# A change to a kernel

A Trainium2 kernel in raw Bass. Each change is traced through the code before it is run; then its result is given, and at the end why.

## The inputs

From the reference program:

~~~python
kernel_name = 'mk_audio_tower_d1_tok_audfeat512_r4_056e57'
~~~

The reference program's inputs, by name, type and shape:

~~~text
x: float32 [64, 64, 7]
L0_tok_W: float32 [128, 4680]
L0_tok_b: float32 [128]
L0_attn_w_qkv: float32 [1536, 128]
L0_attn_u_qkv: float32 [128]
L0_attn_sigma_qkv: float32 []
L0_attn_w_out: float32 [128, 512]
L0_attn_b_out: float32 [128]
L0_attn_u_out: float32 [512]
L0_attn_sigma_out: float32 []
L0_attn_temperature: float32 []
L0_ffn_gate_w: float32 [8, 128]
L0_ffn_w1: float32 [8, 512, 128]
L0_ffn_w2: float32 [8, 128, 512]
L0_ffn_w3: float32 [8, 512, 128]
L0_ffn_sw1: float32 [512, 128]
L0_ffn_sw2: float32 [128, 512]
~~~

## The kernel

This version passes the check below. Parts that the changes do not touch are left out, as marked.

~~~python
from contextlib import ExitStack
import concourse.bass as bass
from concourse import mybir
F32 = mybir.dt.float32
F32R = mybir.dt.float32r
BF16 = mybir.dt.bfloat16
I32 = mybir.dt.int32
U32 = mybir.dt.uint32
ALU = mybir.AluOpType
ACT = mybir.ActivationFunctionType
AX = mybir.AxisListType.X
P = 128
SEQS, LEN, CHANNELS = 64, 64, 8
TILES = SEQS * LEN // P
DIM = 128
HEADS, HEAD_DIM = 8, 64
PAIRS = HEADS // 2
INNER = HEADS * HEAD_DIM
EXPERTS, HIDDEN = 8, 512
HC = HIDDEN // P
SORTED = TILES + EXPERTS - 1
ROW = DIM + 1
C2 = CHANNELS * CHANNELS
C3 = C2 * CHANNELS
LOW = 1 + CHANNELS + C2
UC = C3 // P
EPS = 1e-5
NO_TOKEN = 1 << 20
GROUP = 4
GROUPS = TILES // GROUP
FILL = SORTED // 3
SMALL_STEPS, NORM_STEPS, ROUTE_STEPS = 15, 11, 21
SQUARED_STEP = 7
def spread(ap, axis, shape):
    return ap.unsqueeze(axis).to_broadcast(shape)
def build(nc, x_next, x_prev, w_low, w_high, tok_b, wqkv_t, wqkv, u_qkv, wout_t, wout, u_out, b_out,
          scalars, gate_t, w13_t, w2_t, sw1_t, sw2_t, square, mask_c, steps, out):
    with ExitStack() as ctx:
        def sb(name, shape, dt=F32):
            return ctx.enter_context(nc.sbuf_tensor(name, shape, dt))
        def sem(name):
            return ctx.enter_context(nc.semaphore(name))
# ... lines 43 to 46 left out
        w13 = sb("w13", [P, EXPERTS, 2 * HIDDEN])
# ... lines 48 to 54 stand in the diff
                yield flat[:, at:at + size]
                at += size
        in_c = TILES * CHANNELS
        whigh_in, wqkvT_in, wqkv_sb, wlow_in = parts(
            w13[:].rearrange("p e n -> p (e n)"), UC * CHANNELS * DIM, 3 * INNER, 3 * INNER, CHANNELS * DIM)
# ... lines 60 to 67 stand in the diff
        fill = fill.rearrange("p (t r) -> p t r", r=ROW)
        t3, t4 = (t.rearrange("p (t c) -> p t c", c=CHANNELS) for t in (t3, t4))
        uq = sb("uq", [P, 1])
        woutT = sb("woutT", [P, PAIRS, DIM])
        uo = sb("uo", [P, PAIRS])
        bout = sb("bout", [P, DIM])
# ... lines 74 to 84 stand in the diff
        rev_expert = stepc[:, 0:EXPERTS]
        tile_edges = stepc[:, EXPERTS:EXPERTS + TILES]
        tile_index = stepc[:, EXPERTS + TILES:]
        v = sb("v", [P, TILES, CHANNELS])
        vh = sb("vh", [P, TILES, CHANNELS])
        levels = sb("levels", [P, TILES * (LOW + C2)])
# ... lines 91 to 98 stand in the diff
        utl = sb("utl", [P, UC, P], F32R)
        lowth = sb("lowth", [LOW, P], F32R)
        lowtl = sb("lowtl", [LOW, P], F32R)
        z = sb("z", [P, CHANNELS, DIM])
# ... lines 103 to 122 stand in the diff
        powers = sb("powers", [P, 2])
        scrap = sb("scrap", [P, 1])
        x2t = sb("x2t", [P, P])
        x2n = sb("x2n", [P, DIM])
        logits = sb("logits", [P, TILES, EXPERTS])
# ... lines 128 to 131 left out
        fac = sb("fac", [P, 8])
        def taker(*hosts):
            parts = [[t, 0] for t in hosts]
            def take(*shape):
                size = 1
                for n in shape:
                    size *= n
                for part in parts:
                    flat, at = part
                    if at + size <= flat.shape[1]:
                        part[1] = at + size
                        ap = flat[:, at:at + size]
                        names = "abcd"[:len(shape)]
                        if len(shape) == 1:
                            return ap
                        return ap.rearrange(f"p ({' '.join(names)}) -> p {' '.join(names)}",
# ... lines 148 to 161 stand in the diff
        best = sb("best", [P, 2, TILES])
        tot = late(EXPERTS, TILES)
# ... lines 164 to 168 left out
        pos_f = late(TILES)
        pos = sb("pos", [P, TILES], U32)
# ... lines 171 to 183 stand in the diff
        ids = sb("ids", [P, SORTED], U32)
        rowsT = late(2, P)
        act = late_wide(2, HIDDEN)
# ... lines 187 to 196 stand in the diff
        filled, fill_sent = sem("fill_written"), sem("fill_sent")
        consts_cast = sem("consts_cast")
# ... lines 199 to 220 stand in the diff
        rooted = [sem("ln1_rooted"), sem("ln2_rooted")]
        powers_set = sem("powers_set")
# ... lines 223 to 229 stand in the diff
        out_sent = [sem(f"out_sent{n}") for n in range(GROUPS)]
# ... lines 231 to 239 left out
        def _(sp):
# ... lines 241 to 250 left out
            sp.dma_start(woutT[:], wout_t).then_inc(ld_att, 16)
            sp.dma_start(bout[:], b_out).then_inc(ld_att, 16)
            sp.dma_start(gateT[:], gate_t).then_inc(ld_att, 16)
            sp.dma_start(wqkv_sb, wqkv).then_inc(ld_sn, 16)
            sp.dma_start(wout_sb, wout).then_inc(ld_sn, 16)
            sp.dma_start(uq[:], u_qkv).then_inc(ld_sn, 16)
# ... lines 257 to 270 stand in the diff
                sp.dma_start(x2T_dram[:, bass.ds(t * P, P)], x2t[:]).then_inc(x2T_sent, 16)
# ... lines 272 to 304 left out
        def _(pool):
# ... lines 306 to 314 stand in the diff
            def level3(s, first=False):
                if not first:
                    pool.wait_ge(u4_psum, s)
                shape = [P, 1, C2, CHANNELS]
# ... lines 319 to 374 stand in the diff
            pool.wait_ge(x2_kept, TILES)
# ... lines 376 to 391 left out
        def _(a):
            A = nc.scalar
            for c in range(UC):
                a.wait_ge(ld_sig[c], 16)
# ... lines 396 to 408 stand in the diff
                A.copy(low_tile[:], low[:, bass.ds(s, 1), :].rearrange("p o a -> p (o a)")).then_inc(low_ready, 1)
            def features_hi(s):
                a.wait_ge(u4_psum, s + 1)
                A.copy(uth[:].rearrange("p c t -> p (c t)"), B[0][:]).then_inc(u4_hi, 1)
# ... lines 413 to 419 stand in the diff
                    a.wait_ge(x2T_sent, 16 * t)
                A.copy(x2t[:], B[4][:, 0:P]).then_inc(x2T_sb, 1)
            def keep_x2(t):
# ... lines 423 to 469 stand in the diff
            with a.Fori(2, TILES - 3) as i:
                iteration(i, True, True)
# ... lines 472 to 476 left out
            def x_group_hi(g, k, first=False):
                if not first:
# ... lines 479 to 494 stand in the diff
# ... lines 495 to 527 left out
        def _(d):
# ... lines 529 to 555 left out
            for n in range(TILES // per):
                s2 = B[2 + n][:].rearrange("p (t c) -> p t c", c=C2)
                ts = slice(n * per, (n + 1) * per)
                for into in (low[:, ts, 1 + CHANNELS:LOW], g3[:, ts, :]):
# ... lines 560 to 567 stand in the diff
                return V.tensor_tensor(out_, x_, hi.bitcast(F32), ALU.subtract).then_inc(done, 1)
            for c in range(UC):
                d.wait_ge(w_hi, c + 1)
# ... lines 571 to 578 stand in the diff
# ... lines 579 to 582 left out
            d.wait_ge(norm_mm, 1)
# ... lines 584 to 604 left out
            def one(ap):
                return ap.rearrange("p o c -> p (o c)")
            def carry():
                V.tensor_copy(scrap[:], ones[:, 0:1])
            def layer_norm(n, done, t, src, dst):
# ... lines 610 to 614 left out
                V.tensor_scalar(rstd[:, n, 0:1], meanvar[:, n, 1:2], EPS, None, ALU.add).then_inc(done, 1)
                d.wait_ge(rooted[n], t + 1)
                return V.tensor_scalar(dst, src, meanvar[:, n, 0:1], rstd[:, n, 1:2], ALU.subtract, ALU.mult)
            def weigh(s, half, first=False):
# ... lines 619 to 625 stand in the diff
            def tile_h(t):
                return one(h[:, bass.ds(t, 1), :])
            def first_norm(t):
                d.wait_ge(h_psum, t + 1)
                V.tensor_tensor(tile_h(t), B[3][:, P:P + DIM], tokb[:], ALU.add).then_inc(h_read, 1)
                d.wait_ge(h_read, t + 1)
                carry()
# ... lines 633 to 646 stand in the diff
                    .then_inc(h2_done, 1)
            def second_norm(t, first=False):
                if not first:
                    d.wait_ge(x2_kept, t)
                    d.wait_ge(x2T_psum, t)
                d.wait_ge(h2_done, t + 1)
                carry()
# ... lines 654 to 692 stand in the diff
# ... lines 693 to 695 left out
            x_lo(0)
# ... lines 697 to 714 stand in the diff
                remainder(xgl[k], xg_in[:, k, :], xgh[:, k, :], xg_lo)
# ... lines 716 to 755 left out
            rstep(V.tensor_tensor(upt[:], spread(end_t, 1, se), spread(tile_index, 2, se), ALU.is_le))
# ... lines 757 to 785 stand in the diff
                d.wait_ge(rows_in[k], (j - k) * 8 + 16)
                V.tensor_copy(ids[:, bass.ds(j, 1)], rows[:, k, DIM:ROW].bitcast(U32)).then_inc(id_kept, 1)
            def gate(j, k):
                d.wait_ge(silu_done, j + 1)
                V.tensor_tensor(hid[:, k, :], act[:, k, :], B[2 + 2 * k][:], ALU.mult).then_inc(hid_done, 1)
# ... lines 791 to 808 left out
        def _(pe):
            T = nc.tensor
            def mm(out_, lhsT, rhs, start=True, stop=True):
                return T.matmul(out_, lhsT, rhs, start=start, stop=stop)
            def col(c, n=P):
                return slice(c * n, (c + 1) * n)
            pe.wait_ge(ld_c, 64)
            pe.wait_ge(small, 1)
            mm(B[1][:, 0:TILES * CHANNELS], before, v[:].rearrange("p t c -> p (t c)")).then_inc(s1_psum, 1)
            pe.wait_ge(small, 3)
            per = 512 // C2
            for n in range(TILES // per):
                last = mm(B[2 + n][:], before, e2[:, n * per:(n + 1) * per, :].rearrange("p t c -> p (t c)"))
# ... lines 822 to 827 stand in the diff
            for c in range(PAIRS):
                last = mm(B[6][:, nq:nq + 1], woutT[:, c, :], uo[:, c:c + 1], c == 0, c == PAIRS - 1)
            last.then_inc(norm_mm, 1)
# ... lines 831 to 833 left out
            for c in range(PAIRS):
                last = mm(B[7][:, 1 + c:2 + c], wout_sb[:, col(c)], wu[:, nq:nq + 1])
            last.then_inc(norm_mm, 1)
            pe.wait_ge(norm_step, 4)
# ... lines 838 to 848 stand in the diff
            def project(s, lo, hi, first=False):
                if lo == 0:
                    if not first:
                        pe.wait_ge(z_sb, 2 * s - 1)
                    pe.wait_ge(u4_hi, 2 * s + 2)
                    pe.wait_ge(u4_lo, 2 * s + 2)
                for n in range(lo, hi):
                    half_, c = divmod(n, UC + 1)
                    bank, cols = B[1 + half_][:], col(half_, 512)
                    if c < UC:
                        uh, ul, wh_, wl_ = uth[:, c, :], utl[:, c, :], whigh[:, 0, c, cols], whigh[:, 1, c, cols]
                    else:
                        uh, ul, wh_, wl_ = lowth[:], lowtl[:], wlow[:, 0, cols], wlow[:, 1, cols]
                    mm(bank, uh, wh_, c == 0, False)
                    mm(bank, uh, wl_, False, False)
                    last = mm(bank, ul, wh_, False, c == UC)
# ... lines 865 to 878 stand in the diff
                return mm(out_, lhs[1], rhs[0], False, True)
            def x2_columns(t):
                pe.wait_ge(x2_ready, t + 1)
# ... lines 882 to 977 stand in the diff
            features(2, 1)
# ... lines 979 to 983 left out
            iteration(TILES - 1, False, False, False)
# ... lines 985 to 991 stand in the diff
                    if not first:
                        pe.wait_ge(gelu_done, g * HC + (c + 1 - HC))
# ... lines 994 to 1008 stand in the diff
            mm(B[6][:, 0:TILES * EXPERTS], below, oh[:].rearrange("p t e -> p (t e)"))
            mm(B[7][:, 0:TILES * EXPERTS], ones, oh[:].rearrange("p t e -> p (t e)")).then_inc(rank_psum, 1)
# ... lines 1011 to 1101 left out
    same = n[:, None] // LEN == n[None, :] // LEN
# ... lines 1103 to 1138 left out
~~~

## The check

Each version is built for the chip and then run in the instruction-level simulator with its race detector on. The run must end, and the outputs must be finite and agree with the reference within bounds. A version can fail by a data race, a semaphore race, a deadlock, NaN or inf, wrong values, a read of memory that it has not written, or a refusal by the build. The simulator fills memory that was never written with NaN and refuses most reads of bytes that still belong to an earlier tile. The race detector takes semaphore waits and drains, with what follows from them, as order. Queue order serves between TensorE's matmuls and transposes, except in the row-tile case below; on another engine it does not order a compute instruction's write after an earlier compute instruction's read, whatever the distance. It also counts as data races, when nothing orders them, two engines on one PSUM bank and 32-partition quadrant, reads included; two matmuls from different row tiles of one tiling mode into one bank and quadrant; and two Pool instructions in which different Q7 cores both read or both write the same 16 partitions, the cores being counted from each operand's start partition. A wait on an engine's compute instruction covers its earlier compute instructions. Most reads of SBUF or PSUM bytes last written under another tensor's name are refused, padding included.

## Change 1, to the kernel above

~~~diff
--- before.py
+++ after.py
@@ -48,7 +48,8 @@
         whigh = sb("whigh", [P, 2, UC, CHANNELS * DIM], F32R)
         wlow = sb("wlow", [LOW, 2, CHANNELS * DIM], F32R)
         tokb = sb("tokb", [P, DIM])
-        wqkvT = sb("wqkvT", [P, 2, 3 * INNER], F32R)
+        qkw = sb("qkw", [P, HEADS, DIM])
+        vow = sb("vow", [P, 2, HEADS * DIM], F32R)
         def parts(flat, *sizes):
             at = 0
             for size in sizes:
@@ -60,8 +61,8 @@
         whigh_in = whigh_in.rearrange("p (c n) -> p c n", c=UC)
         wqkv_sb = wqkv_sb.rearrange("p (c d) -> p c d", d=DIM)
         wlow_in = wlow_in[0:LOW, :]
-        e2, xn_in, xp_in, wout_sb, sw1_in, sw2_in = parts(
-            h[:].rearrange("p t d -> p (t d)"), TILES * C2, in_c, in_c, INNER, HIDDEN, HIDDEN)
+        e2, xn_in, xp_in, wout_sb, sw1_in = parts(
+            h[:].rearrange("p t d -> p (t d)"), TILES * C2, in_c, in_c, INNER, HIDDEN)
         e2 = e2.rearrange("p (t a) -> p t a", a=C2)
         xn_in, xp_in = (t.rearrange("p (t c) -> p t c", c=CHANNELS) for t in (xn_in, xp_in))
         fill, t3, t4 = parts(x2[:].rearrange("p t r -> p (t r)"), FILL * ROW, in_c, in_c)
@@ -74,11 +75,9 @@
         scal = sb("scal", [P, 3])
         gateT = sb("gateT", [P, EXPERTS])
         sw1 = sb("sw1", [P, 2, HIDDEN], F32R)
-        sw2 = sb("sw2", [P, 2, HC, DIM], F32R)
+        sw2 = sb("sw2", [P, HC, DIM])
         sq = sb("sq", [P, 5, P])
         ident, before, upto, below, ones = (sq[:, n, :] for n in range(5))
-        before_r = sb("before_r", [P, P], F32R)
-        upto_r = sb("upto_r", [P, P], F32R)
         ident_b = sb("ident_b", [P, P], BF16)
         mask = sb("mask", [P, C3], BF16)
         stepc = sb("stepc", [P, EXPERTS + TILES + SORTED])
@@ -91,8 +90,6 @@
         low = levels[:, 0:TILES * LOW].rearrange("p (t a) -> p t a", a=LOW)
         g3 = levels[:, TILES * LOW:].rearrange("p (t a) -> p t a", a=C2)
         e3 = sb("e3", [P, C3])
-        e3h = sb("e3h", [P, C3], F32R)
-        e3l = sb("e3l", [P, C3], F32R)
         g4 = sb("g4", [P, C3])
         low_tile = sb("low_tile", [P, LOW])
         uth = sb("uth", [P, UC, P], F32R)
@@ -103,20 +100,16 @@
         maskf = z[:].rearrange("p c d -> p (c d)")[:, 0:C3]
         z4 = sb("z4", [P, 4, DIM])
         z1 = sb("z1", [P, DIM])
-        z1h = sb("z1h", [P, DIM], F32R)
-        z1l = sb("z1l", [P, DIM], F32R)
         xn = sb("xn", [P, DIM])
+        xT = sb("xT", [P, P])
         xTh = sb("xTh", [P, P], F32R)
         xTl = sb("xTl", [P, P], F32R)
-        qz = sb("qz", [P, PAIRS, 2, 2, LEN])
-        kT = sb("kT", [P, PAIRS, P])
-        vv = sb("vv", [P, HEADS, HEAD_DIM + 1])
+        xqk = sb("xqk", [P, PAIRS, 2, 2, LEN])
+        xvo = sb("xvo", [P, HEADS, DIM])
         rowmax = sb("rowmax", [P, HEADS])
         prob = sb("prob", [P, HEADS, LEN])
-        rinv = sb("rinv", [P, HEADS])
+        rinv = sb("rinv", [P, 2, HEADS])
         pz = sb("pz", [P, PAIRS, 2, 2, LEN])
-        on = sb("on", [P, HEADS, HEAD_DIM])
-        oT = sb("oT", [P, PAIRS, P])
         stats = sb("stats", [P, 2, 6])
         meanvar = sb("meanvar", [P, 2, 2])
         rstd = sb("rstd", [P, 2, 2])
@@ -148,14 +141,12 @@
                                             **dict(zip(names, shape)))
                 raise AssertionError("no room")
             return take
-        def flat4(t):
-            return t[:].rearrange("p a b c d -> p (a b c d)")
         tail = sb("tail", [P, 2 * HIDDEN])[:]
-        late = taker(levels[:, EXPERTS * HC * DIM:], e3[:], g4[:], vv[:].rearrange("p a b -> p (a b)"),
-                     on[:].rearrange("p a b -> p (a b)"), oT[:].rearrange("p a b -> p (a b)"),
-                     kT[:].rearrange("p a b -> p (a b)"), prob[:].rearrange("p a b -> p (a b)"),
-                     z4[:].rearrange("p a b -> p (a b)"))
-        late_wide = taker(z[:].rearrange("p c d -> p (c d)"), flat4(qz), flat4(pz), tail)
+        late = taker(levels[:, EXPERTS * HC * DIM:], e3[:], g4[:], xvo[:].rearrange("p a b -> p (a b)"),
+                     prob[:].rearrange("p a b -> p (a b)"), z4[:].rearrange("p a b -> p (a b)"))
+        wide = (z[:].rearrange("p c d -> p (c d)"), xqk[:].rearrange("p a b c d -> p (a b c d)"),
+                pz[:].rearrange("p a b c d -> p (a b c d)"), tail)
+        late_wide = taker(*wide)
         w2 = levels[:, 0:EXPERTS * HC * DIM].rearrange("p (e c d) -> p e c d", e=EXPERTS, c=HC)
         oh = late(TILES, EXPERTS)
         pick = late(TILES, EXPERTS)
@@ -171,13 +162,10 @@
         upt = late(SORTED, EXPERTS)
         exp_f = late(SORTED)
         exp_i = sb("exp_i", [P, SORTED], I32)
-        wh = whigh[:].rearrange("p s c n -> p (s c n)")
-        half = HC * GROUP * P
-        ghh = [wh[:, (2 * k) * half:(2 * k + 1) * half].rearrange("p (c t) -> p c t", c=HC) for k in range(2)]
-        ghl = [wh[:, (2 * k + 1) * half:(2 * k + 2) * half].rearrange("p (c t) -> p c t", c=HC) for k in range(2)]
-        gelu = late_wide(2, GROUP * P)
+        gelu_take = taker(*wide)
+        gelu = [[gelu_take(GROUP * P) for c in range(HC)] for k in range(2)]
         xg_in = sb("xg_in", [P, 2, GROUP * P])
-        late_r = taker(wqkvT[:].rearrange("p s n -> p (s n)"))
+        late_r = taker(vow[:].rearrange("p s n -> p (s n)"))
         xgh = late_r(2, GROUP * P)
         xgl = [late_r(GROUP * P), uth[:].rearrange("p c t -> p (c t)")]
         rows = late(2, ROW)
@@ -187,10 +175,7 @@
         hid = late_wide(2, HIDDEN)
         hidT = late_wide(2, HC, P)
         y = late(2, DIM)
-        b56 = ctx.enter_context(nc.psum_tensor("bank56", [P, 2, 512], F32))
-        B = {n: ctx.enter_context(nc.psum_tensor(f"bank{n}", [P, 512], F32)) for n in (0, 1, 2, 3, 4, 7)}
-        B[5], B[6] = b56[:, 0, :], b56[:, 1, :]
-        heads_out = b56[:, :, 0:4 * (HEAD_DIM + 1)].rearrange("p b (h e) -> p b h e", h=4)
+        B = [ctx.enter_context(nc.psum_tensor(f"bank{n}", [P, 512], F32)) for n in range(8)]
         ld_x, ld_c, ld_sn, ld_att, ld_ffn, ld_sw = (
             sem(f"loaded_{n}") for n in ("x", "const", "norms", "attention", "experts", "shared"))
         ld_sig = [sem(f"loaded_signature{c}") for c in range(UC + 1)]
@@ -199,22 +184,21 @@
         pads_zeroed = sem("pads_zeroed")
         ids_written = sem("ids_written")
         w_hi, w_lo = sem("signature_weights_hi"), sem("signature_weights_lo")
-        q_hi, q_lo = sem("qkv_weights_hi"), sem("qkv_weights_lo")
+        ww_psum, ww_hi, ww_lo, qkw_sb = (sem("weight_products_psum"), sem("value_out_weights_hi"),
+                                         sem("value_out_weights_lo"), sem("query_key_weights"))
         sw_hi, sw_lo = sem("shared_weights_hi"), sem("shared_weights_lo")
         small, s1_psum, s2_psum = sem("small_levels"), sem("s1_psum"), sem("s2_psum")
         norm_root, norm_mm, norm_step, exp_temp = (sem("norm_root"), sem("norm_matmul"), sem("norm_step"),
                                                    sem("exp_temperature"))
-        e3_ready, e3_hi, e3_lo, low_ready = sem("e3_ready"), sem("e3_hi"), sem("e3_lo"), sem("low_ready")
+        e3_ready, low_ready = sem("e3_ready"), sem("low_ready")
         u4_psum, u4_hi, u4_lo = sem("u4_psum"), sem("u4_hi"), sem("u4_lo")
         y_psum, z_sb, tree, h_psum, h_read = sem("y_psum"), sem("z_sb"), sem("tree"), sem("h_psum"), sem("h_read")
         ln1, ln2, xn_ready, xT_psum = sem("ln1"), sem("ln2"), sem("xn_ready"), sem("xT_psum")
         xT_hi, xT_lo = sem("xT_hi"), sem("xT_lo")
-        q_psum, k_psum, v_psum = sem("q_psum"), sem("k_psum"), sem("v_psum")
-        q_sb, k_sb, v_sb = sem("q_sb"), sem("k_sb"), sem("v_sb")
+        g_psum, g_sb, vo_psum, vo_sb = sem("xqk_psum"), sem("xqk_sb"), sem("xvo_psum"), sem("xvo_sb")
         s_psum, soft, shifted, exp_done = sem("scores_psum"), sem("row_max"), sem("shifted"), sem("exp_done")
+        summed, normalised = sem("row_sums"), sem("probabilities")
         p_psum, pA_sb, pB_sb = sem("probT_psum"), sem("probT_first_seq"), sem("probT_second_seq")
-        o_psum, o_inv, on_ready, oT_psum, o_sb = (sem("o_psum"), sem("o_inverse"), sem("o_normalised"),
-                                                  sem("oT_psum"), sem("o_sb"))
         h_biased, att_psum, h2_done = sem("h_biased"), sem("attention_psum"), sem("h2_done")
         x2_ready, x2T_psum, x2T_sb, x2_kept = sem("x2_ready"), sem("x2T_psum"), sem("x2T_sb"), sem("x2_kept")
         lg_psum, lg_sb = sem("logits_psum"), sem("logits_sb")
@@ -223,7 +207,6 @@
         route, rank_psum, pos_ready, scattered = (sem("route_step"), sem("rank_psum"), sem("pos_ready"),
                                                   sem("scattered"))
         xg_hi, xg_lo, gelu_done = sem("x_group_hi"), sem("x_group_lo"), sem("gelu_done")
-        gh_hi, gh_lo = sem("gelu_hi"), sem("gelu_lo")
         up_psum, down_psum, added = sem("up_psum"), sem("down_psum"), sem("added")
         x2T_sent = sem("x2T_sent")
         xg_loaded = [sem(f"x_group_loaded{n}") for n in range(2)]
@@ -257,14 +240,14 @@
             sp.dma_start(uo[:], u_out).then_inc(ld_sn, 16)
             sp.dma_start(scal[:], scalars).then_inc(ld_sn, 16)
             sp.dma_start(sw1_in, sw1_t).then_inc(ld_sw, 16)
-            sp.dma_start(sw2_in.rearrange("p (c d) -> p c d", c=HC), sw2_t).then_inc(ld_sw, 16)
+            sp.dma_start(sw2[:], sw2_t).then_inc(ld_sw, 16)
             sp.wait_ge(filled, 1)
             for n in range(SORTED // FILL):
                 sp.dma_start(sorted_rows[n * FILL * P:(n + 1) * FILL * P, :].rearrange("(t p) r -> p t r", p=P),
                              fill).then_inc(fill_sent, 16)
             sp.wait_ge(w_lo, UC + 1)
-            sp.wait_ge(q_lo, 1)
             sp.wait_ge(norm_mm, 2)
+            sp.wait_ge(ww_psum, 4)
             sp.dma_start(w13[:], w13_t).then_inc(ld_ffn, 16)
             def spill(t):
                 sp.wait_ge(x2T_sb, t + 1)
@@ -306,9 +289,7 @@
             nc.gpsimd.memset(powers[:, 0:1], -0.5).then_inc(powers_set, 1)
             nc.gpsimd.memset(powers[:, 1:2], 0.5).then_inc(powers_set, 1)
             pool.wait_ge(powers_set, 2)
-            nc.gpsimd.memset(qz[:], 0.0).then_inc(pads_zeroed, 1)
             nc.gpsimd.memset(pz[:], 0.0).then_inc(pads_zeroed, 1)
-            nc.gpsimd.memset(vv[:, :, HEAD_DIM:], 1.0).then_inc(pads_zeroed, 1)
             nc.gpsimd.memset(fill[:, :, 0:DIM], 0.0)
             nc.gpsimd.memset(fill[:, :, DIM:ROW].bitcast(I32), NO_TOKEN).then_inc(filled, 1)
             G = nc.gpsimd
@@ -319,56 +300,41 @@
                 def by3(t):
                     return t[:].rearrange("p (o a c) -> p o a c", o=1, c=CHANNELS)
                 G.tensor_tensor(by3(e3), spread(low[:, bass.ds(s, 1), 1 + CHANNELS:LOW], 3, shape),
-                                spread(v[:, bass.ds(s, 1), :], 2, shape), ALU.mult).then_inc(e3_ready, 1)
+                                spread(v[:, bass.ds(s, 1), :], 2, shape), ALU.mult)
                 G.tensor_tensor(by3(g4), spread(g3[:, bass.ds(s, 1), :], 3, shape),
-                                spread(vh[:, bass.ds(s, 1), :], 2, shape), ALU.mult)
-            def level3_rest(s):
-                pool.wait_ge(e3_hi, s + 1)
-                G.tensor_tensor(e3l[:], e3[:], e3h[:].bitcast(F32), ALU.subtract).then_inc(e3_lo, 1)
+                                spread(vh[:, bass.ds(s, 1), :], 2, shape), ALU.mult).then_inc(e3_ready, 1)
             def add_channels(s):
                 pool.wait_ge(z_sb, 2 * s + 2)
                 G.tensor_tensor(z4[:], z[:, 0:4, :], z[:, 4:8, :], ALU.add).then_inc(tree, 1)
-                pool.wait_ge(tree, 5 * s + 1)
+                pool.wait_ge(tree, 3 * s + 1)
                 G.tensor_tensor(z4[:, 0:2, :], z4[:, 0:2, :], z4[:, 2:4, :], ALU.add).then_inc(tree, 1)
-                pool.wait_ge(tree, 5 * s + 2)
+                pool.wait_ge(tree, 3 * s + 2)
                 G.tensor_tensor(z1[:], z4[:, 0, :], z4[:, 1, :], ALU.add).then_inc(tree, 1)
-                G.tensor_tensor(z1h[:], z4[:, 0, :], z4[:, 1, :], ALU.add).then_inc(tree, 1)
-                pool.wait_ge(tree, 5 * s + 4)
-                G.tensor_tensor(z1l[:], z1[:], z1h[:].bitcast(F32), ALU.subtract).then_inc(tree, 1)
             def root(n, done, t):
                 pool.wait_ge(done, 3 * t + 3)
                 G.tensor_tensor(rstd[:, n, 1:2], rstd[:, n, 0:1], powers[:, 0:1], ALU.pow) \
                     .then_inc(rooted[n], 1)
-            def iteration(i, f, acc, prev=True):
+            def iteration(i, f, acc):
+                if acc:
+                    add_channels(i + 1)
+                    root(0, ln1, i + 1)
                 if f:
                     level3(i + 3)
-                if prev:
-                    root(1, ln2, i - 1)
-                if acc:
-                    add_channels(i + 1)
-                if f:
-                    level3_rest(i + 3)
-                if acc:
-                    root(0, ln1, i + 1)
+                root(1, ln2, i)
             pool.wait_ge(small, SMALL_STEPS)
             level3(0, True)
             pool.wait_ge(norm_step, SQUARED_STEP)
             G.tensor_tensor(fac[:, 2:4], fac[:, 2:4], powers[:, 1:2].to_broadcast([P, 2]), ALU.pow) \
                 .then_inc(norm_root, 1)
-            level3_rest(0)
             level3(1)
-            level3_rest(1)
             add_channels(0)
             root(0, ln1, 0)
             level3(2)
-            level3_rest(2)
-            iteration(0, True, True, False)
-            with pool.Fori(1, TILES - 3) as i:
+            with pool.Fori(0, TILES - 3) as i:
                 iteration(i, True, True)
             iteration(TILES - 3, False, True)
             iteration(TILES - 2, False, True)
             iteration(TILES - 1, False, False)
-            root(1, ln2, TILES - 1)
             nc.gpsimd.iota(x2[:, :, DIM:ROW].bitcast(I32), pattern=[[P, TILES], [1, 1]], base=0,
                            channel_multiplier=1).then_inc(ids_written, 1)
             pool.wait_ge(pos_ready, 1)
@@ -396,13 +362,11 @@
                 A.copy(whigh[:, 0, c, :], whigh_in[:, c, :]).then_inc(w_hi, 1)
             a.wait_ge(ld_sig[UC], 16)
             A.copy(wlow[:, 0, :], wlow_in).then_inc(w_hi, 1)
-            a.wait_ge(ld_att, 64)
-            A.copy(wqkvT[:, 0, :], wqkvT_in).then_inc(q_hi, 1)
+            a.wait_ge(ww_psum, 4)
+            for n in range(2):
+                A.copy(vow[:, 0, n * 512:(n + 1) * 512], B[5 - 5 * n][:]).then_inc(ww_hi, 1)
             a.wait_ge(ld_sn, 80)
             A.activation(fac[:, 0:1], scal[:, 2:3], ACT.Exp).then_inc(exp_temp, 1)
-            def level3_hi(s):
-                a.wait_ge(e3_ready, s + 1)
-                A.copy(e3h[:], e3[:]).then_inc(e3_hi, 1)
             def low_features(s, first=False):
                 if not first:
                     a.wait_ge(u4_psum, s)
@@ -413,7 +377,8 @@
                 A.copy(lowth[:], B[3][0:LOW, 0:P]).then_inc(u4_hi, 1)
             def x_hi(t):
                 a.wait_ge(xT_psum, t + 1)
-                A.copy(xTh[:], B[4][:, 0:P]).then_inc(xT_hi, 1)
+                A.copy(xTh[:], B[4][:, P:2 * P]).then_inc(xT_hi, 1)
+                A.copy(xT[:], B[4][:, P:2 * P]).then_inc(xT_hi, 1)
             def x2_transposed(t, first=False):
                 a.wait_ge(x2T_psum, t + 1)
                 if not first:
@@ -423,47 +388,40 @@
                 a.wait_ge(x2_ready, t + 1)
                 A.copy(x2[:, bass.ds(t, 1), 0:DIM].rearrange("p o d -> p (o d)"), x2n[:]).then_inc(x2_kept, 1)
             def iteration(i, f, acc, prev=True, second=False):
-                a.wait_ge(q_psum, i + 1)
-                for half_ in range(2):
-                    part = slice(half_ * HEAD_DIM, (half_ + 1) * HEAD_DIM)
-                    A.activation(qz[part, :, :, half_, :],
-                                 B[5][part, :].rearrange("p (c s q) -> p c s q", c=PAIRS, s=2),
-                                 ACT.Copy, scale=fac[part, 1:2]).then_inc(q_sb, 1)
-                a.wait_ge(v_psum, i + 1)
-                A.copy(vv[:, :, 0:HEAD_DIM], B[7][:].rearrange("p (h e) -> p h e", h=HEADS)).then_inc(v_sb, 1)
+                for n in range(2):
+                    a.wait_ge(g_psum, 2 * i + (n + 1))
+                    A.activation(xqk[:, 2 * n:2 * n + 2].rearrange("p c s h q -> p (c s h q)"), B[5 + n][:],
+                                 ACT.Copy, scale=fac[:, 1:2]).then_inc(g_sb, 1)
+                for n in range(2):
+                    a.wait_ge(vo_psum, 2 * i + (n + 1))
+                    A.copy(xvo[:, 4 * n:4 * n + 4, :].rearrange("p h d -> p (h d)"), B[7 - 2 * n][:]) \
+                        .then_inc(vo_sb, 1)
                 if f:
-                    level3_hi(i + 3)
                     low_features(i + 3)
+                if prev:
+                    keep_x2(i - 1)
                 a.wait_ge(shifted, i + 1)
                 A.activation(prob[:], prob[:], ACT.Exp).then_inc(exp_done, 1)
-                if prev:
-                    keep_x2(i - 1)
+                if acc:
+                    x_hi(i + 1)
                 a.wait_ge(p_psum, i + 1)
                 A.copy(pz[0:LEN, :, :, 0, :],
-                       B[5][0:LEN, :].rearrange("k (c h q) -> k c h q", c=PAIRS, h=2)).then_inc(pA_sb, 1)
+                       B[6][0:LEN, :].rearrange("k (c h q) -> k c h q", c=PAIRS, h=2)).then_inc(pA_sb, 1)
                 if prev:
                     x2_transposed(i - 1, second)
-                a.wait_ge(oT_psum, i + 1)
-                A.copy(oT[:].rearrange("p c t -> p (c t)"), B[7][:]).then_inc(o_sb, 1)
-                if acc:
-                    x_hi(i + 1)
                 if f:
                     features_hi(i + 3)
-            level3_hi(0)
             low_features(0, True)
-            level3_hi(1)
             features_hi(0)
             low_features(1)
             a.wait_ge(norm_step, NORM_STEPS)
-            a.wait_ge(pads_zeroed, 3)
+            a.wait_ge(pads_zeroed, 1)
             x_hi(0)
             features_hi(1)
-            level3_hi(2)
             low_features(2)
             features_hi(2)
             a.wait_ge(ld_sw, 32)
             A.copy(sw1[:, 0, :], sw1_in).then_inc(sw_hi, 1)
-            A.copy(sw2[:, 0, :, :].rearrange("p c d -> p (c d)"), sw2_in).then_inc(sw_hi, 1)
             a.wait_ge(fill_sent, 16 * (SORTED // FILL))
             iteration(0, True, True, False)
             iteration(1, True, True, True, True)
@@ -479,16 +437,16 @@
                     a.wait_ge(up_psum, (g - 1) * HC)
                 a.wait_ge(xg_loaded[k], (g - k) * 8 + 16)
                 A.copy(xgh[:, k, :], xg_in[:, k, :]).then_inc(xg_hi, 1)
-            def gelus(g, k):
+            def gelus(g, k, first=False):
+                if not first:
+                    a.wait_ge(down_psum, g - 1)
                 for c in range(HC):
                     a.wait_ge(up_psum, g * HC + (c + 1))
-                    if not (isinstance(g, int) and g == 0 and c < 2):
-                        a.wait_ge(gh_lo, g * HC + (c - 1))
-                    A.activation(gelu[:, c % 2, :], B[c][:], ACT.Gelu).then_inc(gelu_done, 1)
+                    A.activation(gelu[k][c], B[c][:], ACT.Gelu).then_inc(gelu_done, 1)
             x_group_hi(0, 0, True)
             x_group_hi(1, 1, True)
-            gelus(0, 0)
-            gelus(1, 1)
+            gelus(0, 0, True)
+            gelus(1, 1, True)
             x_group_hi(2, 0)
             with a.Fori(2, GROUPS - 2, 2) as g:
                 for k in range(2):
@@ -560,8 +518,6 @@
                     step(V.tensor_tensor(into, into, s2, ALU.add))
             assert n_small == SMALL_STEPS
             d.wait_ge(ld_c, 64)
-            V.tensor_copy(before_r[:], before).then_inc(consts_cast, 1)
-            V.tensor_copy(upto_r[:], upto).then_inc(consts_cast, 1)
             V.tensor_copy(ident_b[:], ident).then_inc(consts_cast, 1)
             V.tensor_copy(mask[:], maskf).then_inc(consts_cast, 1)
             def remainder(out_, x_, hi, done):
@@ -571,8 +527,14 @@
                 remainder(whigh[:, 1, c, :], whigh_in[:, c, :], whigh[:, 0, c, :], w_lo)
             d.wait_ge(w_hi, UC + 1)
             remainder(wlow[:, 1, :], wlow_in, wlow[:, 0, :], w_lo)
-            d.wait_ge(q_hi, 1)
-            remainder(wqkvT[:, 1, :], wqkvT_in, wqkvT[:, 0, :], q_lo)
+            d.wait_ge(ww_psum, 4)
+            for n in range(2):
+                V.tensor_copy(qkw[:, 4 * n:4 * n + 4, :].rearrange("p h d -> p (h d)"), B[3 + n][:]) \
+                    .then_inc(qkw_sb, 1)
+            for n in range(2):
+                d.wait_ge(ww_hi, n + 1)
+                cols = slice(n * 512, (n + 1) * 512)
+                remainder(vow[:, 1, cols], B[5 - 5 * n][:], vow[:, 0, cols], ww_lo)
             nq = 3 * INNER // P
             n_norm = 0
             def nstep(ins):
@@ -619,7 +581,7 @@
                 cs = slice(half * 4, half * 4 + 4)
                 d.wait_ge(y_psum, 2 * s + (half + 1))
                 if half == 0 and not first:
-                    d.wait_ge(tree, 5 * s - 4)
+                    d.wait_ge(tree, 3 * s - 2)
                 V.tensor_tensor(z[:, cs, :], B[1 + half][:].rearrange("p (c d) -> p c d", c=4),
                                 spread(v[:, bass.ds(s, 1), cs].rearrange("p o c -> p (o c)"), 2, [P, 4, DIM]),
                                 ALU.mult).then_inc(z_sb, 1)
@@ -633,14 +595,14 @@
                 layer_norm(0, ln1, t, tile_h(t), xn[:]).then_inc(xn_ready, 1)
                 V.tensor_tensor(tile_h(t), tile_h(t), bout[:], ALU.add).then_inc(h_biased, 1)
             def x_lo(t):
-                d.wait_ge(xT_hi, t + 1)
-                remainder(xTl[:], B[4][:, 0:P], xTh[:], xT_lo)
+                d.wait_ge(xT_hi, 2 * t + 1)
+                remainder(xTl[:], B[4][:, P:2 * P], xTh[:], xT_lo)
             def features_lo(s):
                 d.wait_ge(u4_hi, 2 * s + 2)
                 remainder(utl[:].rearrange("p c t -> p (c t)"), B[0][:], uth[:].rearrange("p c t -> p (c t)"),
                           u4_lo)
                 remainder(lowtl[:], B[3][0:LOW, 0:P], lowth[:], u4_lo)
-            def residual(t, first=False):
+            def residual(t):
                 d.wait_ge(att_psum, t + 1)
                 d.wait_ge(h_biased, t + 1)
                 V.scalar_tensor_tensor(tile_h(t), B[7][:, 0:DIM], fac[:, 6:7], tile_h(t), ALU.mult, ALU.add) \
@@ -654,39 +616,35 @@
                 layer_norm(1, ln2, t, tile_h(t), x2n[:]).then_inc(x2_ready, 1)
             def keep_logits(t):
                 d.wait_ge(lg_psum, t + 1)
-                V.tensor_copy(one(logits[:, bass.ds(t, 1), :]), B[4][:, P:P + EXPERTS]).then_inc(lg_sb, 1)
-            def iteration(i, f, u, acc, prev=True, second=True):
+                V.tensor_copy(one(logits[:, bass.ds(t, 1), :]), B[4][:, 2 * P:2 * P + EXPERTS]).then_inc(lg_sb, 1)
+            def iteration(i, f, u, acc, prev=True):
                 if acc:
                     weigh(i + 1, 1)
-                if prev:
-                    residual(i - 1)
-                d.wait_ge(k_psum, i + 1)
-                V.tensor_copy(kT[:].rearrange("p c t -> p (c t)"), B[6][:]).then_inc(k_sb, 1)
-                if prev:
-                    second_norm(i - 1, second)
+                    first_norm(i + 1)
                 d.wait_ge(s_psum, i + 1)
                 sc = B[4][:].rearrange("p (c k) -> p c k", k=LEN)
                 V.tensor_reduce(rowmax[:], sc, AX, ALU.max).then_inc(soft, 1)
                 d.wait_ge(soft, i + 1)
                 V.tensor_tensor(prob[:], sc, spread(rowmax[:], 2, [P, HEADS, LEN]), ALU.subtract) \
                     .then_inc(shifted, 1)
-                if acc:
-                    first_norm(i + 1)
                 if u:
                     weigh(i + 2, 0)
+                d.wait_ge(exp_done, i + 1)
+                V.reduce_sum(rinv[:, 0, :], prob[:], axis=AX).then_inc(summed, 1)
+                d.wait_ge(summed, 2 * i + 1)
+                V.reciprocal(rinv[:, 1, :], rinv[:, 0, :]).then_inc(summed, 1)
+                d.wait_ge(summed, 2 * i + 2)
+                V.tensor_tensor(prob[:], prob[:], spread(rinv[:, 1, :], 2, [P, HEADS, LEN]), ALU.mult) \
+                    .then_inc(normalised, 1)
+                if acc:
+                    x_lo(i + 1)
                 d.wait_ge(p_psum, i + 1)
                 V.tensor_copy(pz[LEN:P, :, :, 1, :],
-                              B[5][LEN:P, :].rearrange("k (c h q) -> k c h q", c=PAIRS, h=2)).then_inc(pB_sb, 1)
-                d.wait_ge(o_psum, i + 1)
-                inv = rinv[:].rearrange("p (b h) -> p b h", b=2)
-                V.reciprocal(inv.unsqueeze(3), heads_out[:, :, :, HEAD_DIM:]).then_inc(o_inv, 1)
-                d.wait_ge(o_inv, i + 1)
-                V.tensor_tensor(on[:].rearrange("p (b h) e -> p b h e", b=2), heads_out[:, :, :, 0:HEAD_DIM],
-                                spread(inv, 3, [P, 2, 4, HEAD_DIM]), ALU.mult).then_inc(on_ready, 1)
+                              B[6][LEN:P, :].rearrange("k (c h q) -> k c h q", c=PAIRS, h=2)).then_inc(pB_sb, 1)
                 if prev:
                     keep_logits(i - 1)
-                if acc:
-                    x_lo(i + 1)
+                residual(i)
+                second_norm(i, not prev)
                 if f:
                     features_lo(i + 3)
             features_lo(0)
@@ -697,18 +655,14 @@
             features_lo(1)
             weigh(1, 0)
             features_lo(2)
-            d.wait_ge(sw_hi, 2)
+            d.wait_ge(sw_hi, 1)
             remainder(sw1[:, 1, :], sw1_in, sw1[:, 0, :], sw_lo)
-            remainder(sw2[:, 1, :, :].rearrange("p c d -> p (c d)"), sw2_in, sw2[:, 0, :, :].rearrange("p c d -> p (c d)"), sw_lo)
             iteration(0, True, True, True, False)
-            iteration(1, True, True, True, True, True)
-            with d.Fori(2, TILES - 3) as i:
-                iteration(i, True, True, True, True, False)
-            iteration(TILES - 3, False, True, True, True, False)
-            iteration(TILES - 2, False, False, True, True, False)
-            iteration(TILES - 1, False, False, False, True, False)
-            residual(TILES - 1)
-            second_norm(TILES - 1)
+            with d.Fori(1, TILES - 3) as i:
+                iteration(i, True, True, True)
+            iteration(TILES - 3, False, True, True)
+            iteration(TILES - 2, False, False, True)
+            iteration(TILES - 1, False, False, False)
             keep_logits(TILES - 1)
             def x_group_lo(g, k):
                 d.wait_ge(xg_hi, g + 1)
@@ -757,29 +711,18 @@
             rstep(V.reduce_sum(exp_f[:], upt[:], axis=AX))
             V.tensor_scalar(exp_i[:], exp_f[:], float(EXPERTS - 1), None, ALU.min).then_inc(pos_ready, 1)
             assert n_route == ROUTE_STEPS
-            def split_gelu(g, k):
-                for c in range(HC):
-                    d.wait_ge(gelu_done, g * HC + (c + 1))
-                    V.tensor_copy(ghh[k][:, c, :], gelu[:, c % 2, :]).then_inc(gh_hi, 1)
-                    d.wait_ge(gh_hi, g * HC + (c + 1))
-                    remainder(ghl[k][:, c, :], gelu[:, c % 2, :], ghh[k][:, c, :], gh_lo)
             def add_shared(g, k):
                 d.wait_ge(down_psum, g + 1)
                 hg = h[:, bass.ds(g * GROUP, GROUP), :].rearrange("p t d -> p (t d)")
                 V.tensor_tensor(hg, hg, B[4 + k][:], ALU.add).then_inc(added, 1)
-            split_gelu(0, 0)
-            split_gelu(1, 1)
             x_group_lo(2, 0)
             add_shared(0, 0)
             with d.Fori(2, GROUPS - 2, 2) as g:
                 for k in range(2):
                     x_group_lo(g + (k + 1), 1 - k)
-                    split_gelu(g + k, k)
                     add_shared(g + (k - 1), 1 - k)
             x_group_lo(GROUPS - 1, 1)
-            split_gelu(GROUPS - 2, 0)
             add_shared(GROUPS - 3, 1)
-            split_gelu(GROUPS - 1, 1)
             add_shared(GROUPS - 2, 0)
             add_shared(GROUPS - 1, 1)
             def keep_ids(j, k):
@@ -822,6 +765,17 @@
             last.then_inc(s2_psum, 1)
             pe.wait_ge(ld_sn, 80)
             pe.wait_ge(ld_att, 64)
+            pe.wait_ge(small, SMALL_STEPS)
+            for n in range(2):
+                for hd in range(4 * n, 4 * n + 4):
+                    rows_ = slice(hd % 2 * HEAD_DIM, (hd % 2 + 1) * HEAD_DIM)
+                    last = mm(B[3 + n][:, col(hd % 4)], wqkv_sb[rows_, hd // 2, :], wqkv_sb[rows_, PAIRS + hd // 2, :])
+                last.then_inc(ww_psum, 1)
+            for n in range(2):
+                for hd in range(4 * n, 4 * n + 4):
+                    rows_ = slice(hd % 2 * HEAD_DIM, (hd % 2 + 1) * HEAD_DIM)
+                    last = mm(B[5 - 5 * n][:, col(hd % 4)], wqkv_sb[rows_, 2 * PAIRS + hd // 2, :], woutT[rows_, hd // 2, :])
+                last.then_inc(ww_psum, 1)
             nq = 3 * INNER // P
             for c in range(nq):
                 mm(B[6][:, c:c + 1], wqkvT_in[:, col(c)], uq[:])
@@ -838,11 +792,10 @@
             mm(B[6][:, 32:36], ones, nrm[:]).then_inc(norm_mm, 1)
             def features(s, part):
                 if part == 0:
-                    pe.wait_ge(e3_lo, s + 1)
+                    pe.wait_ge(e3_ready, s + 1)
                 for c in range(2 * part, 2 * part + 2):
                     T.matmul(B[0][:, col(c)], g4[:, col(c)], ident, is_transpose=True, start=True, stop=False)
-                    mm(B[0][:, col(c)], e3h[:, col(c)], before_r[:], False, False)
-                    mm(B[0][:, col(c)], e3l[:, col(c)], before_r[:], False, True)
+                    mm(B[0][:, col(c)], e3[:, col(c)], before, False, True)
                 if part == 1:
                     pe.wait_ge(low_ready, s + 1)
                     T.transpose(B[3][0:LOW, 0:P], low_tile[:], ident).then_inc(u4_psum, 1)
@@ -865,14 +818,11 @@
                     if c == UC:
                         last.then_inc(y_psum, 1)
             def accumulate(s):
-                pe.wait_ge(tree, 5 * s + 5)
-                mm(B[3][:, P:P + DIM], upto_r[:], z1h[:], True, False)
-                mm(B[3][:, P:P + DIM], upto_r[:], z1l[:], False, True).then_inc(h_psum, 1)
-            def x_columns(t, first=False):
+                pe.wait_ge(tree, 3 * s + 3)
+                mm(B[3][:, P:P + DIM], upto, z1[:]).then_inc(h_psum, 1)
+            def x_columns(t):
                 pe.wait_ge(xn_ready, t + 1)
-                if not first:
-                    pe.wait_ge(lg_sb, t - 1)
-                T.transpose(B[4][:, 0:P], xn[:], ident).then_inc(xT_psum, 1)
+                T.transpose(B[4][:, P:2 * P], xn[:], ident).then_inc(xT_psum, 1)
             def three(out_, lhs, rhs):
                 mm(out_, lhs[0], rhs[0], True, False)
                 mm(out_, lhs[0], rhs[1], False, False)
@@ -882,96 +832,81 @@
                 T.transpose(B[4][:, 0:P], x2n[:], ident).then_inc(x2T_psum, 1)
             def router(t):
                 pe.wait_ge(x2T_sb, t + 1)
-                mm(B[4][:, P:P + EXPERTS], x2t[:], gateT[:]).then_inc(lg_psum, 1)
-            def iteration(i, f, u, acc, prev=True, second=False):
+                mm(B[4][:, 2 * P:2 * P + EXPERTS], x2t[:], gateT[:]).then_inc(lg_psum, 1)
+            def iteration(i, f, u, acc, prev=True):
                 x = (xTh[:], xTl[:])
-                pe.wait_ge(xT_hi, i + 1)
+                pe.wait_ge(xT_hi, 2 * i + 2)
+                if prev:
+                    pe.wait_ge(vo_sb, 2 * i)
+                for hd in range(HEADS):
+                    by_pair = B[5 + hd // 4][:].rearrange("p (c s h q) -> p c h s q", c=2, s=2, h=2)
+                    last = mm(by_pair[:, hd // 2 % 2, hd % 2, :, :], qkw[:, hd, :], xT[:])
+                    if hd % 4 == 3:
+                        last.then_inc(g_psum, 1)
                 pe.wait_ge(xT_lo, i + 1)
-                for c in range(PAIRS):
-                    last = three(B[5][:, col(c)], [wqkvT[:, n, col(c)] for n in range(2)], x)
-                last.then_inc(q_psum, 1)
-                for c in range(PAIRS):
-                    last = three(B[6][:, col(c)], [wqkvT[:, n, col(PAIRS + c)] for n in range(2)], x)
-                last.then_inc(k_psum, 1)
                 if prev:
                     pe.wait_ge(h2_done, i)
-                three(B[7][:], x, [wqkvT[:, n, 2 * INNER:] for n in range(2)]).then_inc(v_psum, 1)
+                three(B[7][:], x, [vow[:, n, 0:512] for n in range(2)]).then_inc(vo_psum, 1)
                 if u:
                     project(i + 2, 0, 2)
-                pe.wait_ge(q_sb, 2 * i + 2)
-                pe.wait_ge(k_sb, i + 1)
+                pe.wait_ge(g_sb, 2 * i + 1)
+                three(B[5][:], x, [vow[:, n, 512:] for n in range(2)]).then_inc(vo_psum, 1)
+                if acc:
+                    accumulate(i + 1)
+                pe.wait_ge(g_sb, 2 * i + 2)
+                if prev:
+                    pe.wait_ge(lg_sb, i - 1)
                 T.matmul(B[4][:], ident_b[:], mask[:], start=True, stop=False)
                 for c in range(PAIRS):
                     for s in range(2):
-                        last = mm(B[4][:, col(2 * c + s, LEN)], qz[:, c, s, :, :].rearrange("p h q -> p (h q)"),
-                                  kT[:, c, col(s, LEN)], False, c == PAIRS - 1 and s == 1)
+                        last = mm(B[4][:, col(2 * c + s, LEN)],
+                                  xqk[:, c, s, :, :].rearrange("p h q -> p (h q)"),
+                                  xT[:, col(s, LEN)], False, c == PAIRS - 1 and s == 1)
                 last.then_inc(s_psum, 1)
                 if u:
-                    project(i + 2, 2, 4)
-                if acc:
-                    accumulate(i + 1)
-                if u:
+                    project(i + 2, 2, 5)
                     if acc:
                         pe.wait_ge(z_sb, 2 * i + 4)
-                    project(i + 2, 4, 6)
-                pe.wait_ge(exp_done, i + 1)
+                    project(i + 2, 5, 7)
+                pe.wait_ge(normalised, i + 1)
                 for c in range(PAIRS):
-                    last = T.transpose(B[5][:, col(c)], prob[:, 2 * c:2 * c + 2, :].rearrange("p s k -> p (s k)"),
+                    last = T.transpose(B[6][:, col(c)], prob[:, 2 * c:2 * c + 2, :].rearrange("p s k -> p (s k)"),
                                        ident)
                 last.then_inc(p_psum, 1)
+                if acc:
+                    x_columns(i + 1)
                 if prev:
                     x2_columns(i - 1)
                 if u:
-                    project(i + 2, 6, 7)
-                pe.wait_ge(v_sb, i + 1)
+                    project(i + 2, 7, 8)
+                pe.wait_ge(vo_sb, 2 * i + 2)
                 pe.wait_ge(pA_sb, i + 1)
                 pe.wait_ge(pB_sb, i + 1)
-                for c in range(PAIRS):
-                    for hd in range(2):
-                        n = 2 * c + hd
-                        last = mm(heads_out[:, n // 4, n % 4, :], pz[:, c, hd, :, :].rearrange("k s q -> k (s q)"), vv[:, n, :])
-                last.then_inc(o_psum, 1)
+                for hd in range(HEADS):
+                    last = mm(B[7][:, 0:DIM], pz[:, hd // 2, hd % 2, :, :].rearrange("k s q -> k (s q)"),
+                              xvo[:, hd, :], hd == 0, hd == HEADS - 1)
+                last.then_inc(att_psum, 1)
                 if prev:
                     router(i - 1)
                 if u:
-                    project(i + 2, 7, 8)
-                if f:
-                    features(i + 3, 0)
-                pe.wait_ge(on_ready, i + 1)
-                for c in range(PAIRS):
-                    last = T.transpose(B[7][:, col(c)], on[:, 2 * c:2 * c + 2, :].rearrange("p s k -> p (s k)"),
-                                       ident)
-                last.then_inc(oT_psum, 1)
-                if u:
-                    project(i + 2, 8, 9)
-                pe.wait_ge(o_sb, i + 1)
-                for c in range(PAIRS):
-                    last = mm(B[7][:, 0:DIM], oT[:, c, :], woutT[:, c, :], c == 0, c == PAIRS - 1)
-                last.then_inc(att_psum, 1)
-                if u:
-                    project(i + 2, 9, 10)
-                if acc:
-                    if prev:
-                        x_columns(i + 1)
-                    else:
-                        x_columns(i + 1, True)
+                    project(i + 2, 8, 10)
                 if f:
                     pe.wait_ge(h_read, i + 2)
+                    features(i + 3, 0)
                     features(i + 3, 1)
-            pe.wait_ge(small, SMALL_STEPS)
-            pe.wait_ge(norm_mm, 3)
+            pe.wait_ge(consts_cast, 2)
             pe.wait_ge(norm_step, 5)
-            pe.wait_ge(consts_cast, 4)
+            pe.wait_ge(ww_lo, 2)
+            pe.wait_ge(qkw_sb, 2)
             features(0, 0)
             features(0, 1)
             pe.wait_ge(w_lo, UC + 1)
-            pe.wait_ge(q_lo, 1)
             project(0, 0, 10, True)
             accumulate(0)
             pe.wait_ge(h_read, 1)
             features(1, 0)
             features(1, 1)
-            x_columns(0, True)
+            x_columns(0)
             pe.wait_ge(z_sb, 2)
             project(1, 0, 10)
             features(2, 0)
@@ -985,7 +920,7 @@
             pe.wait_ge(lg_sb, TILES - 1)
             x2_columns(TILES - 1)
             router(TILES - 1)
-            pe.wait_ge(sw_lo, 2)
+            pe.wait_ge(sw_lo, 1)
             def up(g, k, first=False):
                 pe.wait_ge(xg_lo, g + 1)
                 for c in range(HC):
@@ -994,15 +929,13 @@
                     three(B[c][:], [sw1[:, n, col(c)] for n in range(2)], (xgh[:, k, :], xgl[k])) \
                         .then_inc(up_psum, 1)
             def down(g, k, first=False):
-                pe.wait_ge(gh_lo, (g + 1) * HC)
+                pe.wait_ge(gelu_done, (g + 1) * HC)
                 if not first:
                     pe.wait_ge(added, g - 1)
                 for t in range(GROUP):
                     for c in range(HC):
-                        out_, gh_h, gh_l = B[4 + k][:, col(t)], ghh[k][:, c, col(t)], ghl[k][:, c, col(t)]
-                        mm(out_, gh_h, sw2[:, 0, c, :], c == 0, False)
-                        mm(out_, gh_h, sw2[:, 1, c, :], False, False)
-                        last = mm(out_, gh_l, sw2[:, 0, c, :], False, c == HC - 1)
+                        last = mm(B[4 + k][:, col(t)], gelu[k][c][:, col(t)], sw2[:, c, :],
+                                  c == 0, c == HC - 1)
                 last.then_inc(down_psum, 1)
             up(0, 0, True)
             pe.wait_ge(route, 5)
~~~

### Trace

1. The hunks, in order.
- Allocation: `wqkvT` becomes `qkw` and `vow` (F32R). `sw2_in` goes and `sw2` is plain F32 [P, HC, DIM]. `before_r`, `upto_r`, `e3h/e3l`, `z1h/z1l`, `qz`, `kT`, `vv`, `on`, `oT` go. `xT`, `xqk`, `xvo` come and `rinv` doubles.
- `late`, `late_wide`, `gelu_take` and `late_r` get new hosts. `B` becomes eight separate PSUM tensors. Semaphores are renamed.
- SP: `sw2` is loaded directly, and the `w13` load waits `ww_psum >= 4`.
- Pool: two memsets go, `e3_ready` moves to the `g4` product, `tree` counts 3 a tile, the loop is reordered.
- ACT: `vow` hi is copied from B[5] and B[0]; `xTh` and `xT` from `B[4][:, P:2P]`; `xqk` from B[5], B[6]; `xvo` from B[7], B[5]; `pz` from B[6]; `gelus` waits `down_psum`.
- DVE: `qkw` from B[3], B[4]; `vow` lo; softmax normalised in SBUF; logits at `B[4][:, 2P:]`; `split_gelu` goes.
- PE: sixteen new weight-product matmuls, a new `iteration`, new prologue waits, single-pass `down`.

2. Space. Removed per partition: `wqkvT` 12 KiB, half of `sw2` 2, `before_r/upto_r` 1, `e3h/e3l` 4, `z1h/z1l` 1, `qz` 4, `kT` 2, `vv` about 2, `on` 2, `oT` 2, about 32 KiB. Added: `qkw` 4, `vow` 8, `xT` 0.5, `xqk` 4, `xvo` 4, about 20.5 KiB. SBUF use shrinks and PSUM stays at eight banks.

3. Do the takers fit? `late_r` has 2048 elements and gives `xgh` 1024 and `xgl[0]` 512. `gelu_take` needs 8 × 512 = 4096 from four hosts of 1024, an exact fit. `late_wide` gives `act`, `hid`, `hidT`, 1024 each.
For `late`: `levels` has 32 × (73 + 64) = 4384 elements, and 4384 − 4096 = 288 remain. The hosts are 288, 512, 512, 1024, 512, 512, total 3360, against 5416 before. The printed takes are `oh`, `pick`, `tot` 256 each, `pos_f` 32, `upt` 312, `exp_f` 39, `rows` 258, `rowsT` 256, `y` 256, total 1921. Lines 164 to 168 are left out, so the sum cannot be finished; the printed part fits.

4. The new weight products on PE. The loop is `for hd in range(4 * n, 4 * n + 4)` with `rows_ = slice(hd % 2 * HEAD_DIM, (hd % 2 + 1) * HEAD_DIM)`. Run by hand for n = 0:
- hd 0: operands `wqkv_sb[0:64, 0, :]` and `wqkv_sb[0:64, 4, :]`, output `B[3][:, 0:128]`.
- hd 1: operands `wqkv_sb[64:128, 0, :]` and `wqkv_sb[64:128, 4, :]`, output `B[3][:, 128:256]`.
- hd 2: partitions 0:64, output `B[3][:, 256:384]`.
- hd 3: partitions 64:128, output `B[3][:, 384:512]`.

Each matmul has K = 64, M = 128, N = 128, and writes all four quadrants of bank 3.

5. Are these different row tiles? The Trainium skill, "TensorE: Matmul & The Clock Gate", states that the row of the tile position comes from the partition where `lhsT` and `rhs` start, and that matmuls in distinct row groups run at the same time. So hd 0 is row tile 0 and hd 1 is row tile 64, both in the same 64-row mode.

6. What orders hd 1 after hd 0? The loop body holds only `last = mm(...)`. The one increment, `last.then_inc(ww_psum, 1)`, comes after hd 3. The last waits before the loop are `pe.wait_ge(ld_sn, 80)`, `pe.wait_ge(ld_att, 64)` and `pe.wait_ge(small, SMALL_STEPS)`; no wait or drain stands between the two matmuls. The check accepts TensorE queue order except across row tiles, and counts two matmuls from different row tiles of one mode into one bank and quadrant as a data race. The Trainium skill, "PSUM — Partial Sum Buffer", says the same of the chip: different row tiles may not access one bank at once, and software must synchronise them. Disjoint columns do not lift this, since the unit is bank and quadrant. The conflict is present on every schedule. It repeats for n = 1 in B[4], and in the second loop with `woutT[rows_, hd // 2, :]` in B[5] and B[0].

7. Does the run reach the loop? `small` must reach 15. Its steps run on DVE and need `s1_psum` and `s2_psum`, both issued by PE before the new wait. That wait also orders the writes to B[3], B[4], B[5] after DVE's reads `s2 = B[2 + n]` for n = 0..3 (`per` = 8). `ld_sn` has five loads, 80. Nothing blocks, so hd 0 and hd 1 execute.

8. Operand legality. The new matmuls take F32 on both sides, with both operands starting on the same partition, 0 or 64. `three` gets `xTh/xTl` with `vow`, all F32R. `remainder(vow[:, 1, cols], B[...], ...)` has one PSUM input. The query product writes `by_pair[:, c, h, :, :]`, 2 runs of 64 with step 128, inside one bank. No printed operand breaks a stated rule.

9. Readers of the products. ACT reads B[5] then B[0] after `ww_psum >= 4`. DVE reads B[3] and B[4] at the same time, which are other banks, and reads B[5] only after `d.wait_ge(ww_hi, n + 1)`. PE reuses B[0] and B[3] after `pe.wait_ge(ww_lo, 2)` and `pe.wait_ge(qkw_sb, 2)`. These close.

10. `x_hi` and `x_lo`. ACT reads `B[4][:, P:2P]` twice: `xTh` brings `xT_hi` to 2t + 1, `xT` to 2t + 2. DVE waits `d.wait_ge(xT_hi, 2 * t + 1)` and then reads the same bank region. For t = 0 the wait is 1, while the `xT` copy that gives 2 may still run. ACT and DVE then read bank 4 on all quadrants with nothing ordering them, and the check counts reads. This is a second race, later than step 6. Lines 693 to 695 before `x_lo(0)` are left out, but in the loop `x_lo(i + 1)` follows only `normalised` work.

11. Counts. `tree`: three increments a tile; `accumulate(s)` waits 3s + 3 and `weigh` waits 3s − 2, the first add of tile s − 1. `g_psum`, `g_sb`, `vo_psum`, `vo_sb`: two a tile, ending at 64 for i = 31. `pads_zeroed` is 1, `consts_cast` 2, `sw_hi` and `sw_lo` 1. `pe.wait_ge(lg_sb, i - 1)` at i = 2 needs `keep_logits(0)`, done in DVE iteration 1 after `router(0)` in PE iteration 1. All agree.

12. Removed waits. `pe.wait_ge(norm_mm, 3)` goes; `norm_step >= 5` remains, and the steps behind it are left out. The `qz` memset is not needed, because ACT writes all 1024 elements of `xqk` each trip. `gelus(g)` waits `down_psum >= g - 1` before reusing buffer k, whose last reader is `down(g - 2)`.

13. Ranking. The row-tile conflict of step 6 is certain and sits in the PE prologue, before any attention tile; the bank 4 double read of step 10 follows it and is of the same kind. A build refusal could come only from the unprinted `late` takes. The forecast is a data race, first between the hd 0 and hd 1 matmuls in bank 3.

Verdict before the run: it fails with a data race (chance of passing: 3 in 100).

### Result

The version failed with a data race.

~~~text
PsumBankConflict: PSUM bank conflict (core 0): PE WRITE(bank3) and the earlier PE WRITE(bank3) both use PSUM bank 3, partitions 0-31, and nothing orders them: the earlier instruction is PE instruction #6 and engine PE is only synchronized with PE instructions through #5. PSUM collision: two Tensor Engine matmuls from different row tiles (stationary operands at SBUF partitions 0 and 64, tiling mode 64x128) write the same PSUM bank quadrant (partitions 0-127 and 0-127) without ordering. The PE array runs different row tiles of one tiling mode concurrently; on trn2 this is NRT error 1004 (PSUM_COLLISION) at 4 or more fp32 columns per matmul and silently wrong sums at 1-2 columns.
Prior Instruction I-1549 :  PE Matmult wait:S[small_levels]>=15 out=[dt.float32@bank3_set:[[512, 128], [1, 128]]] in=[dt.float32@w13_set+6144:[[8192, 64], [1, 128]], dt.float32@w13_set+5632:[[8192, 64], [1, 128]]] start_tensor_calc=True stop_tensor_calc=True tile_size=(64, 128) tile_position=(0, 0) 
Current Instruction I-1550 :  PE Matmult out=[dt.float32@bank3_set+128:[[512, 128], [1, 128]]] in=[dt.float32@w13_set+530432:[[8192, 64], [1, 128]], dt.float32@w13_set+529920:[[8192, 64], [1, 128]]] start_tensor_calc=True stop_tensor_calc=True tile_size=(64, 128) tile_position=(64, 0) 
~~~

## Trying a fix

Step 6 holds: I-1549 and I-1550 are the hd 0 and hd 1 products in bank 3, row tiles 0 and 64. Each bank must keep to one row tile. Step 10's read also needs `xT_hi` 2t + 2, and `x2_columns(i - 1)` may write bank 4 during those reads.

~~~diff
--- before.py
+++ after.py
@@ -596,5 +596,5 @@
                 V.tensor_tensor(tile_h(t), tile_h(t), bout[:], ALU.add).then_inc(h_biased, 1)
             def x_lo(t):
-                d.wait_ge(xT_hi, 2 * t + 1)
+                d.wait_ge(xT_hi, 2 * t + 2)
                 remainder(xTl[:], B[4][:, P:2 * P], xTh[:], xT_lo)
             def features_lo(s):
@@ -768,12 +768,12 @@
             pe.wait_ge(small, SMALL_STEPS)
             for n in range(2):
-                for hd in range(4 * n, 4 * n + 4):
+                for hd in range(n, HEADS, 2):
                     rows_ = slice(hd % 2 * HEAD_DIM, (hd % 2 + 1) * HEAD_DIM)
-                    last = mm(B[3 + n][:, col(hd % 4)], wqkv_sb[rows_, hd // 2, :], wqkv_sb[rows_, PAIRS + hd // 2, :])
+                    last = mm(B[3 + n][:, col(hd // 2)], wqkv_sb[rows_, hd // 2, :], wqkv_sb[rows_, PAIRS + hd // 2, :])
                 last.then_inc(ww_psum, 1)
             for n in range(2):
-                for hd in range(4 * n, 4 * n + 4):
+                for hd in range(n, HEADS, 2):
                     rows_ = slice(hd % 2 * HEAD_DIM, (hd % 2 + 1) * HEAD_DIM)
-                    last = mm(B[5 - 5 * n][:, col(hd % 4)], wqkv_sb[rows_, 2 * PAIRS + hd // 2, :], woutT[rows_, hd // 2, :])
+                    last = mm(B[5 - 5 * n][:, col(hd // 2)], wqkv_sb[rows_, 2 * PAIRS + hd // 2, :], woutT[rows_, hd // 2, :])
                 last.then_inc(ww_psum, 1)
             nq = 3 * INNER // P
@@ -841,5 +841,5 @@
                 for hd in range(HEADS):
                     by_pair = B[5 + hd // 4][:].rearrange("p (c s h q) -> p c h s q", c=2, s=2, h=2)
-                    last = mm(by_pair[:, hd // 2 % 2, hd % 2, :, :], qkw[:, hd, :], xT[:])
+                    last = mm(by_pair[:, hd // 2 % 2, hd % 2, :, :], qkw[:, hd % 2 * PAIRS + hd // 2, :], xT[:])
                     if hd % 4 == 3:
                         last.then_inc(g_psum, 1)
@@ -876,4 +876,5 @@
                 if acc:
                     x_columns(i + 1)
+                    pe.wait_ge(xT_lo, i + 2)
                 if prev:
                     x2_columns(i - 1)
@@ -885,5 +886,5 @@
                 for hd in range(HEADS):
                     last = mm(B[7][:, 0:DIM], pz[:, hd // 2, hd % 2, :, :].rearrange("k s q -> k (s q)"),
-                              xvo[:, hd, :], hd == 0, hd == HEADS - 1)
+                              xvo[:, hd % 2 * PAIRS + hd // 2, :], hd == 0, hd == HEADS - 1)
                 last.then_inc(att_psum, 1)
                 if prev:
~~~

Even heads now fill banks 3 and 5 from row tile 0, odd heads banks 4 and 0 from row tile 64. Slot `hd % 2 * PAIRS + hd // 2` finds each head again in `qkw` and `xvo`. The new `xT_lo` wait closes no cycle: `x_lo(i + 1)` needs only `normalised` and `x_columns(i + 1)`, both behind it. Space is unchanged. The remaining risk is a fault in unprinted lines or in the tail, which the first stop hid. Chance of passing: 77 in 100.

The patched version passed the check.

The run confirms that the patched version passes the whole check; it was not run on a chip. The patch cures the collision: no bank gets both row tiles. It keeps the change but gives up overlap of `x2_columns(i - 1)` with `x_hi` and `x_lo`. "Each bank must keep to one row tile" is too strong: a wait would also do. "Needs only" leaves out ACT's two copies. Neither bank 4 wait was tested alone.

## Why change 1 failed

Queue order does not separate writes from two row tiles of one tiling mode to one bank and quadrant, even at disjoint columns. The message and the Trainium skill, "PSUM — Partial Sum Buffer", agree, and the skill reports error 1004 from 4 fp32 columns per matmul. These write 128, so a chip would be harmed too (not run). Before the change these weight products did not exist; the printed projections took operands over all 128 partitions, or `LOW` partitions from 0.

The trace in hindsight. Steps 4 to 6 decided it and named the exact pair, hd 0 and hd 1 in bank 3. Step 3 is false in "against 5416 before": the earlier hosts total 288 + 520 + 7 × 512 = 4392. Steps 7 and 12 rested on left-out `small` and `norm_step` lines, step 3 on left-out takes. The result settles two doubts: the takes fit, since the kernel built, and the run reached the loop. The second fault, step 10, was not reached in the failing run. The trace missed a third pairing on bank 4: `x2_columns(i - 1)` waited for neither `x_hi(i + 1)` nor `x_lo(i + 1)`. The patched version has neither: `d.wait_ge(xT_hi, 2 * t + 2)` holds DVE until both ACT copies finish, and `pe.wait_ge(xT_lo, i + 2)` holds PE until all three reads are done.

To carry over. When new matmuls take operands sliced at different start partitions, such as heads at 0 and 64, list the row tile and PSUM bank of each. Two row tiles of one tiling mode writing one bank and quadrant need separate banks, or a wait or an explicit drain between them, even at disjoint columns.
